# A change to a kernel

A Trainium2 kernel in raw Bass for eight cores. Each change is traced through the code before it is run; then its result is given, and at the end why.

## The inputs

From the reference program:

~~~python
kernel_name = 'mk_prb_d1_jaxref_2048_5a4065'
def setup_inputs(seed: int = 0):
    np.random.seed(seed)
    _w = jnp.asarray
    def _L0_attn_setup():
        import jax, jax.numpy as jnp
        import numpy as np
        NUM_HEADS = 16
        LN_EPS = 1e-05
        def _rope(x):
            S, D = (x.shape[-2], x.shape[-1])
            rot = D // 2
            inv_freq = 1.0 / 10000.0 ** (jnp.arange(0, rot, 2, dtype=jnp.float32) / rot)
            ang = jnp.arange(S, dtype=jnp.float32)[:, None] * inv_freq[None, :]
            ang = jnp.repeat(ang, 2, axis=-1)
            cos, sin = (jnp.cos(ang), jnp.sin(ang))
            xr, xp = (x[..., :rot], x[..., rot:])
            x1, x2 = (xr[..., 0::2], xr[..., 1::2])
            rot_half = jnp.stack((-x2, x1), axis=-1).reshape(xr.shape)
            xr = xr * cos + rot_half * sin
            return jnp.concatenate([xr, xp], axis=-1)
        key = jax.random.key(seed)
        k1, k2, k3 = jax.random.split(key, 3)
        B, S, D = (4, 2048, 2048)
        X = jax.random.normal(k1, (B, S, D), dtype=jnp.float32)
        ln_w = jnp.ones((D,), dtype=jnp.float32)
        ln_b = jnp.zeros((D,), dtype=jnp.float32)
        W_in = jax.random.normal(k2, (D, 3 * D), dtype=jnp.float32) * 0.02
        W_out = jax.random.normal(k3, (D, D), dtype=jnp.float32) * 0.02
        return {'X': X, 'ln_w': ln_w, 'ln_b': ln_b, 'W_in': W_in, 'W_out': W_out}
    _L0_attn_in = _L0_attn_setup()
    def _L0_ffn_setup():
        import jax, jax.numpy as jnp
        import numpy as np
        ZERO_POINT = 128.0
        def _dequant(wq, scale):
            return (wq.astype(jnp.float32) - ZERO_POINT) * scale[:, None]
        key = jax.random.key(seed)
        ks = jax.random.split(key, 7)
        H, I = (2048, 8192)
        B, S = (2, 2048)
        hidden_state = jax.random.normal(ks[0], (B, S, H), dtype=jnp.float32)
        gate_w = jax.random.randint(ks[1], (I, H), 0, 256, dtype=jnp.int32)
        up_w = jax.random.randint(ks[2], (I, H), 0, 256, dtype=jnp.int32)
        down_w = jax.random.randint(ks[3], (H, I), 0, 256, dtype=jnp.int32)
        gate_scale = jax.random.uniform(ks[4], (I,), dtype=jnp.float32) * 0.02
        up_scale = jax.random.uniform(ks[5], (I,), dtype=jnp.float32) * 0.02
        down_scale = jax.random.uniform(ks[6], (H,), dtype=jnp.float32) * 0.02
        return {'hidden_state': hidden_state, 'gate_w': gate_w, 'gate_scale': gate_scale, 'up_w': up_w, 'up_scale': up_scale, 'down_w': down_w, 'down_scale': down_scale}
    _L0_ffn_in = _L0_ffn_setup()
    _d = {
        "L0_attn_X": _L0_attn_in["X"],
        "L0_attn_ln_w": _L0_attn_in["ln_w"],
        "L0_attn_ln_b": _L0_attn_in["ln_b"],
        "L0_attn_W_in": _L0_attn_in["W_in"],
        "L0_attn_W_out": _L0_attn_in["W_out"],
        "L0_ffn_gate_w": _L0_ffn_in["gate_w"],
        "L0_ffn_gate_scale": _L0_ffn_in["gate_scale"],
        "L0_ffn_up_w": _L0_ffn_in["up_w"],
        "L0_ffn_up_scale": _L0_ffn_in["up_scale"],
        "L0_ffn_down_w": _L0_ffn_in["down_w"],
        "L0_ffn_down_scale": _L0_ffn_in["down_scale"],
    }
    _x0 = _d["L0_attn_X"]
    _d["L0_attn_X"] = jax.random.normal(jax.random.fold_in(jax.random.key(seed), 1), (4, 2048, 2048), dtype=_x0.dtype)
    del _x0
    return _d
~~~

## The kernel

This version passes the check below. Parts that the changes do not touch are left out, as marked.

~~~python
import math
from contextlib import ExitStack
import numpy as np
import ml_dtypes
import concourse.bass as bass
import concourse.mybir as mybir
from concourse.bass_utils import run_bass_kernel_spmd
F32 = mybir.dt.float32
BF16 = mybir.dt.bfloat16
AF = mybir.ActivationFunctionType
ALU = mybir.AluOpType
AX = mybir.AxisListType
BF = ml_dtypes.bfloat16
B, S, D, NH, DH, II = 4, 2048, 2048, 16, 128, 8192
ND = D // 128
NT = S // 128
NTO = 8
NI = II // 128
SCALE = 1.0 / math.sqrt(DH)
EPS = 1e-5
INV_D = 1.0 / D
def tiles_of(p):
# ... lines 23 to 32 stand in the diff
PLACE = [{t: i for i, t in enumerate(ts)} for ts in TILES]
TURNS = [[t for t in ts if t[0][1:] == "R"] for ts in TILES]
SQUARES = [("Q", 0, 0), ("Q", 1, 0), ("K", 0, 0), ("K", 1, 0), ("K", 0, 1), ("K", 1, 1)]
SQUARE_STEP = [20, 29, 39, 43, 47, 52]
NORM_STEP = [25, 28, 31, 35, 41, 42, 45, 46, 50, 51, 55, 58]
NORM_TURN = [False] * 4 + [True, False] * 3 + [True, True]
DEN_STEP = [5] * 7 + [7]
def plan_of(p):
    work = []
    for i, (kind, t) in enumerate(TILES[p]):
        work += [(0.5 if kind == "V" else 1.0, ("mm", i, c)) for c in range(ND)]
        if kind[1:] == "P":
# ... lines 45 to 52 left out
PLAN = [None] + [plan_of(p) for p in range(1, 8)]
EARLY = [0, 1, 2, 4, 5, 7]
FILL = [[] for _ in range(64)]
# ... lines 56 to 62 stand in the diff
        d = {}
        def din(name, shape, dtype):
            d[name] = nc.dram_tensor(name, shape, dtype, kind="ExternalInput").ap()
        din("xb", [S, D], F32)
        din("wip", [24, 128, 4096], F32)
# ... lines 68 to 71 left out
        din("cosp", [128, S], F32)
        din("sinp", [128, S], F32)
        din("lnwc", [128, ND], F32)
        din("lnbc", [128, ND], F32)
# ... lines 76 to 78 left out
        din("pmat", [128, 128], BF16)
        din("idf", [128, 128], F32)
        d["out"] = nc.dram_tensor("out", [NTO * 128, D], F32, kind="ExternalOutput").ap()
        d["xns"] = nc.dram_tensor("xns", [128, ND, 1024], BF16, kind="Internal").ap()
        d["ctxs"] = nc.dram_tensor("ctxs", [NH, 128, 1024], BF16, kind="Internal").ap()
        self.d = d
        def at(name, shape, dtype, offset):
            return nc.alloc_sbuf_tensor_at(name, shape, dtype, offset=offset)
# ... lines 87 to 89 left out
        self.ones_bb = at("ones_bb", [128, 128], BF16, c + 512)
        self.n128 = at("n128_r", [1, 512], BF16, c + 768)
        self.hsr = at("hsr", [1, 512], BF16, c + 1792)
        self.rstd = at("rstd_sb", [128, NT], F32, c + 2816)
        self.nmr = at("nmr_sb", [128, NT], F32, c + 2880)
        self.r1p = at("r1p", [128, NT], F32, c + 2944)
        self.eps_c = at("eps_c", [128, 1], F32, c + 3008)
        self.lnw = at("lnw_sb", [128, ND], F32, c + 3072)
        self.lnb = at("lnb_sb", [128, ND], F32, c + 3136)
        self.pm = at("pm_sb", [128, 128], BF16, c + 3200)
        self.idf = at("idf_sb", [128, 128], F32, c + 3456)
        self.ones_f = at("ones_f", [128, 128], F32, c + 3968)
        self.bst = at("bst", [128, 4, 4, 6], F32, c + 4480)
# ... lines 103 to 113 stand in the diff
        self.qm = at("qm", [128, 2], F32, c + 5632)
        self.km = at("km", [128, 2], F32, c + 5664)
        self.biasc = [at(f"biasc{i}", [128, 2], F32, c + 5696 + 32 * i) for i in range(2)]
        a = 22272
        self.xn2 = [at(f"xn2_{k}", [128, ND * 512], BF16, a + 16384 * k) for k in range(4)]
        self.cos = at("cos_sb", [128, S], F32, 87808)
        self.sin = at("sin_sb", [128, S], F32, 96000)
        self.k2 = [at(f"k2_{i}", [128, 2 * S], BF16, 104192 + 8192 * i) for i in range(2)]
        self.q2 = [at(f"q2_{i}", [128, 2 * 1024], BF16, 120576 + 4096 * i) for i in range(2)]
        self.v2 = [at(f"v2_{i}", [128, NT * 256], BF16, 128768 + 8192 * i) for i in range(2)]
        self.wbf = [at(f"wbf{i}", [128, 4096], BF16, 145152 + 8192 * i) for i in range(3)]
        self.wf32 = [at(f"wf32_{i}", [128, 512], F32, 169728 + 2048 * i) for i in range(4)]
# ... lines 126 to 136 left out
        self.xt = [at(f"xt{t}", [128, D], F32, o) for t, o in enumerate(xt_at)]
        self.xnst = [at("xnst0", [128, 8, 512], BF16, 136960), at("xnst1", [128, 8, 512], BF16, 218880)]
        self.bt = [at(f"bt{i}", [128, 128], F32, 202496 + 512 * i) for i in range(4)]
        self.ri = at("ri", [128, 512], F32, 206592)
# ... lines 141 to 146 left out
        self.xnfm = at("xnfm", [128, ND * 1024], BF16, 153344)
# ... lines 148 to 158 left out
        self.pst = b[2:6]
        self.psc = b[2:4]
        self.pcx = b[4:6]
        self.ptu = b[6]
        self.pmi = b[7]
        self.po = b[0:2]
# ... lines 165 to 171 stand in the diff
        self.s_mv = sem("s_mv")
# ... lines 173 to 180 stand in the diff
        self.s_bt = sem("s_bt")
        self.s_bT = sem("s_bT")
# ... lines 183 to 188 stand in the diff
        self.s_wc = sem("s_wc")
        self.s_pj = sem("s_pj")
        self.s_ev = sem("s_ev")
        self.s_tu = sem("s_tu")
        self.s_ta = sem("s_ta")
        self.s_ts = sem("s_ts")
# ... lines 195 to 197 left out
        self.s_nr = sem("s_nr")
# ... lines 199 to 218 left out
        self.s_r1p = sem("s_r1p")
# ... lines 220 to 237 left out
        self.nv = 0
        self.na = 0
    def evicted(self, p, tile):
        return 28 * p + PLACE[p][tile] + 1
    def turned(self, p, tile):
        return 6 * p + TURNS[p].index(tile) + 1
    def sync(self, e):
        d = self.d
        self.load_x(e, 0)
        for i, (name, dst) in enumerate([("lnwc", self.lnw), ("lnbc", self.lnb), ("idf", self.idf)]):
# ... lines 248 to 276 stand in the diff
                self.spill_ctx(e, 2 * g - 1)
            if g < 6:
                self.load_w(e, 3 * (g + 2))
            self.spill_ctx(e, 2 * g)
            if g < 6:
                self.load_w(e, 3 * (g + 2) + 1)
# ... lines 283 to 327 left out
                    self.load_ds(e, tg, fg)
        e.wait_ge(self.s_st, 16 * 32)
    def load_x(self, e, t):
# ... lines 331 to 341 stand in the diff
            e.dma_start(out=self.d["xns"][:, 8 * q:8 * q + 8, k * 512:(k + 1) * 512], in_=self.xnst[q][:, :, :]
                        ).then_inc(self.s_xd[q], 16)
# ... lines 344 to 365 left out
    def tensor(self, e):
        self.first_tensor(e)
        self.attn_tensor(e)
        self.out_tensor(e)
# ... lines 370 to 414 stand in the diff
        if c == 0 and n >= 2:
            e.wait_ge(self.s_ev, n - 1)
        if kind == "V":
            m = e.matmul(self.pj[n % 2][:, 0:256],
                         self.xn2[t // 4][:, c * 512 + (t % 4) * 128:c * 512 + (t % 4) * 128 + 128],
                         self.wbf[2][:, c * 256:c * 256 + 256], start=(c == 0), stop=(c == ND - 1))
        else:
            half = 128 if kind[1] == "P" else 0
            m = e.matmul(self.pj[n % 2][:, :],
                         self.wbf[0 if kind[0] == "Q" else 1][:, c * 256 + half:c * 256 + half + 128],
                         self.xn2[t][:, c * 512:c * 512 + 512], start=(c == 0), stop=(c == ND - 1))
        if c == ND - 1:
            m.then_inc(self.s_pj, 1)
    def turn_tensor(self, e, p, r):
        n = 6 * p + r
        e.wait_ge(self.s_ev, self.evicted(p, TURNS[p][r]))
        if p == 0 and r == 0:
            e.wait_ge(self.s_const[3], 16)
        if n:
            e.wait_ge(self.s_ts, n)
        if p and r == 0:
            e.wait_ge(self.s_nr, 12 * p)
        e.matmul(self.ptu[:, :], self.pm[:, :], self.rraw[n % 2][:, :], start=True, stop=True
                 ).then_inc(self.s_tu, 1)
# ... lines 439 to 445 stand in the diff
        elif NORM_TURN[j]:
            if j == 4:
                e.wait_ge(self.s_ts, 6 * p + 6)
            else:
                e.wait_ge(self.s_nr, 12 * p + (j if j == 11 else j - 1))
        elif j in (0, 5):
            e.wait_ge(self.s_rc, 4 * (p - 1) + (1 if j == 0 else 2))
        else:
            e.wait_ge(self.s_nr, 12 * p + (j if j < 4 else j - 1))
# ... lines 455 to 461 stand in the diff
            hh, qg, kb = s // 32, s // 16 % 2, s % 16
            if s == 0:
                e.wait_ge(self.s_ro, 6 * g + 6)
                e.wait_ge(self.s_ev, max(self.evicted(g, ("QP", 1)), self.evicted(g, ("KP", 3))))
# ... lines 466 to 472 stand in the diff
            if g < 7:
                p = g + 1
                for what in PLAN[p][s]:
                    if what[0] == "mm":
                        i, c = what[1:]
                        if c == 0 and TILES[p][i] == ("QR", 0):
                            e.wait_ge(self.s_wc, 24 * p + 8)
                        if c == 0 and TILES[p][i] == ("KR", 0):
                            e.wait_ge(self.s_wc, 24 * p + 16)
                        if c == 0 and TILES[p][i] == ("V", 0):
                            e.wait_ge(self.s_wc, 24 * p + 24)
                        self.proj_tensor(e, p, i, c)
                    elif what[0] == "turn":
                        self.turn_tensor(e, p, what[1])
                    else:
                        self.norm_tensor(e, p, what[1])
# ... lines 489 to 497 left out
    def context_tensor(self, e, m):
# ... lines 499 to 501 left out
        if m % 64 < 16:
            e.wait_ge(self.s_ev, self.evicted(g, ("V", kb)))
# ... lines 504 to 507 left out
    def den_tensor(self, e, u):
# ... lines 509 to 512 left out
        if u == 0:
            e.wait_ge(self.s_nr, 12)
        elif p < 8 and u % 4 in (1, 2):
            e.wait_ge(self.s_nr, 12 * p + (4 if u % 4 == 1 else 10))
# ... lines 517 to 531 left out
    def out_tensor(self, e):
# ... lines 533 to 544 left out
        for i in range(2, 32):
# ... lines 546 to 553 left out
            first = 14 if i < 8 else 0
# ... lines 555 to 562 left out
    def ffn_tensor(self, e):
        e.wait_ge(self.s_poe, 26)
        for tg in range(2):
            for ic in range(NI):
                isc, i2, sl = ic // 2, ic % 2, ic % 2
                n, par = tg * NI + ic, isc % 2
                for gate in (True, False):
# ... lines 570 to 577 left out
                    dst = self.pg[sl] if gate else self.pu[sl]
# ... lines 579 to 587 left out
            for fg in range(4):
                for pc in range(4):
# ... lines 590 to 596 left out
                    for tb in range(4):
# ... lines 598 to 606 left out
                        if pc == 3:
                            e.matmul(self.pd[tb][:, :], self.hsr[0:1, tb * 128:(tb + 1) * 128],
                                     self.n128[0:1, :], start=False, stop=True).then_inc(self.s_dt, 1)
    def hsum_tensor(self, e, tg, ic):
# ... lines 611 to 613 left out
        e.matmul(self.phs[:, :], self.ones_bb[:, :], self.hfm[:, ic * 512:(ic + 1) * 512],
                 start=(ic == 0), stop=(ic == NI - 1)).then_inc(self.s_hs, 1)
    def vmark(self, inst):
# ... lines 617 to 676 stand in the diff
            n = 16 * k + c
            if k and c % 8 == 0:
                e.wait_ge(self.s_xd[c // 8], 16)
            e.wait_ge(self.s_te, n + 1)
            e.tensor_mul(self.xnst[c // 8][:, c % 8, :], self.pst[n % 4][:, :], self.ri[:, :]
                         ).then_inc(self.s_tn, 1)
    def turn_vector(self, e, p, r):
        kind, t = TURNS[p][r]
        n = 6 * p + r
# ... lines 686 to 693 stand in the diff
        e.wait_ge(self.s_ts, n + 1)
        for h in range(2):
            m = e.tensor_add(dst[64 * h:64 * h + 64, h * size + t * 512:h * size + t * 512 + 512],
                             self.ra[n % 2][64 * h:64 * h + 64, :], self.rs[64 * h:64 * h + 64, :])
        m.then_inc(self.s_ro, 1)
    def norm_vector(self, e, p, j):
        kind, h, half = SQUARES[j // 2]
        o = (0 if kind == "Q" else 2 + 2 * half) + j % 2
        e.wait_ge(self.s_nm, 12 * p + j + 1)
        e.reduce_max(self.mx[:, h, o:o + 1], self.nbank(p, j)[:, :], axis=AX.X).then_inc(self.s_nr, 1)
    def bound_vector(self, e, p):
        e.wait_ge(self.s_nr, 12 * p + 12)
        self.vmark(e.reduce_max(self.qm[:, :], self.mx[:, :, 0:2], axis=AX.X))
        self.vmark(e.reduce_max(self.km[:, :], self.mx[:, :, 2:6], axis=AX.X))
        e.wait_ge(self.s_vself, self.nv)
        self.vmark(e.tensor_add(self.qm[:, :], self.qm[:, :], self.km[:, :]))
        e.wait_ge(self.s_vself, self.nv)
        if p >= 2:
            e.wait_ge(self.s_ex, 64 * (p - 1))
        e.tensor_scalar(self.biasc[p % 2][:, :], self.qm[:, :], -0.5 * SCALE, None, ALU.mult).then_inc(self.s_bi, 1)
# ... lines 714 to 738 left out
    def sum_vector(self, e, u, part):
# ... lines 740 to 750 left out
        if part == 2:
            e.wait_ge(self.s_sm, 3 * u + 3)
            self.vmark(e.tensor_add(t[:, 0:1024], t[:, 0:1024], t[:, 1024:2048]))
            e.wait_ge(self.s_vself, self.nv)
# ... lines 755 to 757 left out
    def scale_vector(self, e, u):
# ... lines 759 to 762 left out
        e.reciprocal(self.rb[:, :], self.pmi[:, :]).then_inc(self.s_rc, 1)
        e.wait_ge(self.s_rc, u + 1)
        e.wait_ge(self.s_av, 16 * u + 16)
        if g < 7:
            if g >= 2:
                e.wait_ge(self.s_cd[h % 2], 16 * (g - 1))
            dst, o = self.ctx[g % 2], h % 2 * 1024 + qg * 512
        else:
# ... lines 771 to 777 stand in the diff
                e.wait_ge(self.s_dt, 16 * tg)
            e.tensor_copy(self.hsr[:, :], self.phs[0:1, :]).then_inc(self.s_he, 1)
            for fg in range(4):
# ... lines 781 to 791 left out
                for t4 in range(4):
# ... lines 793 to 796 left out
                    if n == 0:
                        e.wait_ge(self.s_r1p, 1)
                    else:
                        e.wait_ge(self.s_ad, n)
                    e.tensor_scalar(self.sst[:, :], self.xst[:, :], self.r1p[:, t:t + 1], self.nmr[:, t:t + 1],
                                    ALU.mult, ALU.add).then_inc(self.s_ax, 1)
# ... lines 803 to 805 left out
    def amark(self, inst):
        inst.then_inc(self.s_aself, 1)
        self.na += 1
    def scalar(self, e):
        self.first_scalar(e)
        self.attn_scalar(e)
# ... lines 812 to 858 stand in the diff
        src = self.pj[n % 2]
        e.wait_ge(self.s_pj, n + 1)
        if kind == "V":
            if p >= 2:
                e.wait_ge(self.s_av, 64 * (p - 1))
            e.activation(self.v2[p % 2][:, t * 256:(t + 1) * 256], src[:, 0:256], AF.Copy).then_inc(self.s_ev, 1)
        elif kind[1] == "R":
            r = 6 * p + TURNS[p].index((kind, t))
            if r >= 2:
                e.wait_ge(self.s_tu, r - 1)
                e.wait_ge(self.s_ta, r - 1)
            e.activation(self.rraw[r % 2][:, :], src[:, :], AF.Copy).then_inc(self.s_ev, 1)
        else:
            dst, size = (self.q2[p % 2], 1024) if kind[0] == "Q" else (self.k2[p % 2], 2048)
            e.activation(dst[0:64, size + t * 512:size + t * 512 + 512], src[0:64, :], AF.Copy)
            e.activation(dst[64:128, t * 512:t * 512 + 512], src[64:128, :], AF.Copy).then_inc(self.s_ev, 1)
    def square_scalar(self, e, p, j):
        kind, h, half = SQUARES[j]
        if 6 * p + j:
            e.wait_ge(self.s_nm, 12 * p + 2 * j)
        e.wait_ge(self.s_ro, self.turned(p, (kind + "R", 2 * half + 1)))
        e.wait_ge(self.s_ev, self.evicted(p, (kind + "P", 2 * half + 1)))
        if kind == "Q":
            src = self.q2[p % 2][:, h * 1024:(h + 1) * 1024]
        else:
            src = self.k2[p % 2][:, h * 2048 + half * 1024:h * 2048 + half * 1024 + 1024]
        e.activation(self.sqb[:, :], src, AF.Square).then_inc(self.s_sq, 1)
    def attn_scalar(self, e):
        for n in range(64 * 8):
# ... lines 888 to 896 left out
            e.activation(self.ebig[:, kb * 512:kb * 512 + 512], self.psc[n % 2][:, :], AF.Exp,
                         bias=self.biasc[g % 2][:, hh:hh + 1], scale=SCALE).then_inc(self.s_ex, 1)
# ... lines 899 to 916 left out
    def ffn_scalar(self, e):
        d = self.d
        for tg in range(2):
            for ic in range(NI):
# ... lines 921 to 924 left out
                elif tg == 0:
                    e.wait_ge(self.s_woc, 64)
                elif tg:
                    e.wait_ge(self.s_ga, 16 * tg)
                e.activation(self.sgp[:, :], self.pg[sl][:, :], AF.Silu, scale=self.gsc[:, ic:ic + 1]
                             ).then_inc(self.s_sg, 1)
                e.wait_ge(self.s_u, n + 1)
                e.activation(self.sup[:, :], self.pu[sl][:, :], AF.Identity, scale=self.usc[:, ic:ic + 1]
                             ).then_inc(self.s_su, 1)
            for fg in range(4):
                for t4 in range(4):
# ... lines 936 to 939 left out
                                ).then_inc(self.s_xs, 16)
                    e.wait_ge(self.s_ad, n + 1)
# ... lines 942 to 959 stand in the diff
            p = g + 1
            for s in range(64):
                for what in PLAN[p][s]:
                    if what[0] == "turn":
                        self.turn_pool(e, p, what[1])
# ... lines 965 to 1001 left out
    def cast_part(self, e, j, q):
        p, w, n = j // 3, j % 3, 8 * j + q
        e.wait_ge(self.s_wl[n % 4], 16 * (n // 4 + 1))
# ... lines 1005 to 1021 stand in the diff
                     ).then_inc(self.s_ta, 1)
def build_program():
# ... lines 1024 to 1033 left out
def host_prep(inputs):
# ... lines 1035 to 1045 left out
    wip = np.empty((24, 128, 4096), np.float32)
# ... lines 1047 to 1066 left out
    shared = dict(
        wip=wip, wop=wop, gbp=gbp, ubp=ubp, dwp=dwp,
# ... lines 1069 to 1073 left out
        idf=np.eye(128, dtype=np.float32),
    )
    pm = np.zeros((128, 128), np.float32)
# ... lines 1077 to 1083 left out
    for c in range(8):
# ... lines 1085 to 1090 left out
        cos, sin = np.cos(ang2).T.astype(np.float32), np.sin(ang2).T.astype(np.float32)
# ... lines 1092 to 1106 left out
~~~

## The check

Each version is built for the chip and then run in the instruction-level simulator with its race detector on. The run must end, and the outputs must be finite and agree with the reference within bounds. A version can fail by a data race, a semaphore race, a deadlock, NaN or inf, wrong values, a read of memory that it has not written, or a refusal by the build. The simulator fills memory that was never written with NaN and refuses most reads of bytes that still belong to an earlier tile.

## Change 1, to the kernel above

~~~diff
--- before.py
+++ after.py
@@ -23,10 +23,8 @@
     if p:
         return ([(k + x, t) for k, n in (("Q", 2), ("K", 4)) for t in range(n) for x in "RP"]
                 + [("V", t) for t in range(16)])
-    out = []
-    for t in range(4):
-        if t < 2:
-            out += [("QR", t), ("QP", t)]
+    out = [(k + x, t) for k in "QK" for t in range(2) for x in "RP"] + [("V", t) for t in range(8)]
+    for t in (2, 3):
         out += [("KR", t), ("KP", t)] + [("V", 4 * t + i) for i in range(4)]
     return out
 TILES = [tiles_of(p) for p in range(8)]
@@ -56,7 +54,7 @@
 for _i in range(len(EARLY) * 14):
     FILL[24 + _i * 40 // (len(EARLY) * 14)].append((_i // 14, _i % 14))
 LATE = [8, 9] + EARLY + [3, 6] + list(range(10, 32))
-BATCHES = [[0], [1], [2], [3], [4, 5, 6, 7], [8, 9, 10, 11], [12, 13, 14, 15]]
+BATCHES = [(0, 1), (1, 2), (2, 3), (3, 4), (4, 6), (6, 8), (8, 10), (10, 12), (12, 14), (14, 16)]
 class Program:
     def __init__(self, nc, st):
         self.nc = nc
@@ -103,11 +101,10 @@
         self.mv = at("mv", [128, NT, 2], F32, c + 4864)
         self.lnv = at("lnv", [128, NT], F32, c + 4992)
         self.xst = at("xst0", [128, 512], F32, c + 3072)
-        self.rsq = at("rsq", [128, NT], F32, c + 5120)
-        self.v1 = at("v1", [128, NT], F32, c + 5184)
-        self.ln2 = at("ln2", [128, NT], F32, c + 5248)
-        self.r2 = at("r2", [128, NT], F32, c + 5312)
-        self.ir2 = at("ir2", [128, NT], F32, c + 5376)
+        self.sqa = at("sqa", [128, NTO], F32, c + 5120)
+        self.ln2 = at("ln2", [128, NTO], F32, c + 5248)
+        self.ngm = at("ngm", [128, NT], F32, c + 5312)
+        self.eps2_c = at("eps2_c", [128, 1], F32, c + 5376)
         self.sc = at("sc", [128, NT], F32, c + 5440)
         self.nm = at("nm", [128, NT], F32, c + 5504)
         self.mx = at("mx", [128, 2, 6], F32, c + 5568)
@@ -165,7 +162,8 @@
         self.pg, self.pu, self.pd = b[0:2], b[2:4], b[0:4]
         self.phs, self.sst = b[4], b[6]
         sem = lambda name: st.enter_context(nc.semaphore(name))
-        self.s_const = [sem(f"s_const{i}") for i in range(8)]
+        self.s_const = [sem(f"s_const{i}") for i in range(6)]
+        self.s_cs = [sem(f"s_cs{i}") for i in range(4)]
         self.s_vconst = sem("s_vconst")
         self.s_ldx = [sem(f"s_ldx{i}") for i in range(16)]
         self.s_bs = sem("s_bs")
@@ -173,8 +171,7 @@
         self.s_aself = sem("s_aself")
         self.s_vself = sem("s_vself")
         self.s_rs = sem("s_rs")
-        self.s_v1 = sem("s_v1")
-        self.s_r2 = sem("s_r2")
+        self.s_ng = sem("s_ng")
         self.s_sc = sem("s_sc")
         self.s_xha = sem("s_xha")
         self.s_xhp = sem("s_xhp")
@@ -183,6 +180,7 @@
         self.s_ri = sem("s_ri")
         self.s_tr = sem("s_tr")
         self.s_te = sem("s_te")
+        self.s_td = sem("s_td")
         self.s_tn = sem("s_tn")
         self.s_xd = [sem(f"s_xd{i}") for i in range(2)]
         self.s_wl = [sem(f"s_wl{i}") for i in range(4)]
@@ -248,29 +246,36 @@
             e.dma_start(out=dst[:, :], in_=d[name][:, :]).then_inc(self.s_const[i], 16)
         for t in (1, 2, 3):
             self.load_x(e, t)
-        self.load_w(e, 0)
-        for i, (name, dst) in enumerate([("pmat", self.pm), ("cosp", self.cos), ("sinp", self.sin)]):
-            e.dma_start(out=dst[:, :], in_=d[name][:, :]).then_inc(self.s_const[3 + i], 16)
+        self.load_turns(e, 0)
+        e.dma_start(out=self.pm[:, :], in_=d["pmat"][:, :]).then_inc(self.s_const[3], 16)
+        for q in range(4):
+            self.load_wpart(e, q)
+        self.load_x(e, 4)
+        for q in range(4, 8):
+            self.load_wpart(e, q)
+        for t in (5, 6, 7):
+            self.load_x(e, t)
+        self.spill_x(e, 0)
         self.load_w(e, 1)
-        for t in (4, 5, 6, 7):
-            self.load_x(e, t)
         self.load_w(e, 2)
-        e.wait_ge(self.s_tr, 16)
+        self.load_turns(e, 1)
         for t in (8, 9):
             self.load_x(e, t)
-        self.spill_x(e, 0)
         e.wait_ge(self.s_tr, 32)
-        for t in (10, 11, 12, 13):
+        for t in (10, 11):
             self.load_x(e, t)
         self.spill_x(e, 1)
-        e.wait_ge(self.s_xd[0], 32)
-        self.load_x(e, 14)
-        e.wait_ge(self.s_xd[1], 32)
-        self.load_x(e, 15)
+        for t in (12, 13):
+            self.load_x(e, t)
+        self.load_turns(e, 2)
+        for q in range(2):
+            e.wait_ge(self.s_xd[q], 32)
+            self.load_x(e, 14 + q)
+        self.load_turns(e, 3)
         self.load_w(e, 3)
         self.load_w(e, 4)
         for i, (name, dst) in enumerate([("gscp", self.gsc), ("uscp", self.usc)]):
-            e.dma_start(out=dst[:, :], in_=d[name][:, :]).then_inc(self.s_const[6 + i], 16)
+            e.dma_start(out=dst[:, :], in_=d[name][:, :]).then_inc(self.s_const[4 + i], 16)
         for g in range(7):
             self.load_w(e, 3 * (g + 1) + 2)
             if g:
@@ -331,11 +336,16 @@
         e.dma_start(out=self.xt[t][:, :], in_=self.d["xb"][t * 128:(t + 1) * 128, :]).then_inc(self.s_ldx[t], 16)
     def load_w(self, e, j):
         for q in range(8):
-            n = 8 * j + q
-            if n >= 4:
-                e.wait_ge(self.s_wc, n - 3)
-            e.dma_start(out=self.wf32[n % 4][:, :], in_=self.d["wip"][j, :, q * 512:(q + 1) * 512]
-                        ).then_inc(self.s_wl[n % 4], 16)
+            self.load_wpart(e, 8 * j + q)
+    def load_wpart(self, e, n):
+        if n >= 4:
+            e.wait_ge(self.s_wc, n - 3)
+        e.dma_start(out=self.wf32[n % 4][:, :], in_=self.d["wip"][n // 8, :, n % 8 * 512:(n % 8 + 1) * 512]
+                    ).then_inc(self.s_wl[n % 4], 16)
+    def load_turns(self, e, t):
+        for name, dst in (("cosp", self.cos), ("sinp", self.sin)):
+            e.dma_start(out=dst[:, t * 512:(t + 1) * 512], in_=self.d[name][:, t * 512:(t + 1) * 512]
+                        ).then_inc(self.s_cs[t], 16)
     def spill_x(self, e, k):
         for q in range(2):
             e.wait_ge(self.s_tn, 16 * k + 8 * q + 8)
@@ -370,45 +380,90 @@
         self.ffn_tensor(e)
     def first_tensor(self, e):
         e.wait_ge(self.s_const[2], 16)
-        e.wait_ge(self.s_vconst, 4)
-        for k in range(4):
-            if k < 2:
-                e.wait_ge(self.s_bt, 4 * k + 4)
-                if k:
-                    e.wait_ge(self.s_ri, k)
-                for i in range(4):
-                    m = e.transpose(self.pmi[:, i * 128:(i + 1) * 128], self.bt[i][:, :], self.idf[:, :])
-                m.then_inc(self.s_bT, 1)
-            if k == 0:
-                e.wait_ge(self.s_xha, 4)
-            else:
-                e.wait_ge(self.s_xhp, 4 * k)
+        e.wait_ge(self.s_vconst, 5)
+        self.chunks_tensor(e, 0, range(4))
+        self.bt_tensor(e, 0)
+        self.chunks_tensor(e, 0, range(4, ND))
+        self.ready_tensor(e, 0)
+        e.wait_ge(self.s_wc, 8)
+        self.pair_tensor(e, "Q", 0)
+        self.chunks_tensor(e, 1, range(4))
+        self.bt_tensor(e, 1)
+        self.chunks_tensor(e, 1, range(4, ND))
+        self.ready_tensor(e, 1)
+        self.pair_tensor(e, "Q", 1)
+        e.wait_ge(self.s_wc, 16)
+        self.pair_tensor(e, "K", 0)
+        self.pair_tensor(e, "K", 1)
+        e.wait_ge(self.s_wc, 24)
+        self.values_tensor(e, 0)
+        self.norm_tensor(e, 0, 0)
+        self.values_tensor(e, 1)
+        self.norm_tensor(e, 0, 1)
+        self.values_tensor(e, 2)
+        self.values_tensor(e, 3)
+        self.norm_tensor(e, 0, 2)
+        for c in range(ND):
+            self.chunks_tensor(e, 2, (c,))
+            self.values_tensor(e, 4 + c // 4, c % 4)
+            if c in (3, 11, 15):
+                self.norm_tensor(e, 0, {3: 3, 11: 4, 15: 5}[c])
+        self.ready_tensor(e, 2)
+        self.pair_tensor(e, "K", 2)
+        self.norm_tensor(e, 0, 6)
+        for c in range(ND):
+            self.chunks_tensor(e, 3, (c,))
+            self.values_tensor(e, 8 + c // 4, c % 4)
+            if c == 3:
+                self.norm_tensor(e, 0, 7)
+        self.ready_tensor(e, 3)
+        self.pair_tensor(e, "K", 3)
+        self.values_tensor(e, 12)
+        self.values_tensor(e, 13)
+        self.norm_tensor(e, 0, 8)
+        self.norm_tensor(e, 0, 9)
+        self.values_tensor(e, 14)
+        self.norm_tensor(e, 0, 10)
+        self.norm_tensor(e, 0, 11)
+        self.values_tensor(e, 15)
+    def bt_tensor(self, e, k):
+        e.wait_ge(self.s_bt, 4 * k + 4)
+        if k:
+            e.wait_ge(self.s_ri, k)
+        for i in range(4):
+            m = e.transpose(self.pmi[:, i * 128:(i + 1) * 128], self.bt[i][:, :], self.idf[:, :])
+        m.then_inc(self.s_bT, 1)
+    def chunks_tensor(self, e, k, cs):
+        if cs[0] == 0:
+            e.wait_ge(self.s_xha, 4 + 2 * k)
+            e.wait_ge(self.s_xhp, 1 + 2 * k)
+        for c in cs:
+            n = 16 * k + c
+            if n >= 4:
+                b = n - 4
+                if b < 32:
+                    e.wait_ge(self.s_te, b + 1)
+                    e.wait_ge(self.s_tn, b + 1)
+                elif b % 2 == 0:
+                    e.wait_ge(self.s_te, 32 + (b - 32) // 2 + 1)
+                else:
+                    e.wait_ge(self.s_td, (b - 32) // 2 + 1)
+            for i in range(4):
+                m = e.transpose(self.pst[n % 4][:, i * 128:(i + 1) * 128],
+                                self.xt[4 * k + i][:, c * 128:(c + 1) * 128], self.idf[:, :])
+            m.then_inc(self.s_tr, 1)
+    def ready_tensor(self, e, k):
+        e.wait_ge(self.s_te, 16 * (k + 1) if k < 2 else 32 + 8 * (k - 1))
+        if k >= 2:
+            e.wait_ge(self.s_td, 8 * (k - 1))
+    def pair_tensor(self, e, kind, t):
+        for x in "RP":
             for c in range(ND):
-                n = 16 * k + c
-                if n >= 4:
-                    e.wait_ge(self.s_te, n - 3)
-                    if n - 4 < 32:
-                        e.wait_ge(self.s_tn, n - 3)
-                for i in range(4):
-                    m = e.transpose(self.pst[n % 4][:, i * 128:(i + 1) * 128],
-                                    self.xt[4 * k + i][:, c * 128:(c + 1) * 128], self.idf[:, :])
-                m.then_inc(self.s_tr, 1)
-            for i, (kind, t) in enumerate(TILES[0]):
-                if (t // 4 if kind == "V" else t) != k:
-                    continue
-                if i in (0, 2, 4):
-                    e.wait_ge(self.s_wc, 4 * i + 8)
-                if i == 0 or (kind, t) in (("QR", 1), ("KR", 2), ("KR", 3)):
-                    e.wait_ge(self.s_te, 16 * k + 16)
-                for c in range(ND):
-                    self.proj_tensor(e, 0, i, c)
-                if kind[1:] == "P":
-                    self.turn_tensor(e, 0, TURNS[0].index((kind[0] + "R", t)))
-                if kind == "V" and t in (8, 9, 10, 11):
-                    for j in (2 * (t - 8), 2 * (t - 8) + 1):
-                        self.norm_tensor(e, 0, j)
-        for j in range(8, 12):
-            self.norm_tensor(e, 0, j)
+                self.proj_tensor(e, 0, PLACE[0][kind + x, t], c)
+        self.turn_tensor(e, 0, TURNS[0].index((kind + "R", t)))
+    def values_tensor(self, e, t, quarter=None):
+        for c in range(ND) if quarter is None else range(4 * quarter, 4 * quarter + 4):
+            self.proj_tensor(e, 0, PLACE[0]["V", t], c)
     def proj_tensor(self, e, p, i, c):
         kind, t = TILES[p][i]
         n = 28 * p + i
@@ -439,7 +494,11 @@
     def norm_tensor(self, e, p, j):
         e.wait_ge(self.s_sq, 6 * p + j // 2 + 1)
         if p == 0:
-            if j:
+            if j in (9, 11):
+                e.wait_ge(self.s_ts, 6)
+            if j >= 9:
+                e.wait_ge(self.s_nr, j - 1)
+            elif j:
                 e.wait_ge(self.s_nr, j)
             else:
                 e.wait_ge(self.s_ri, 2)
@@ -455,7 +514,7 @@
         e.matmul(self.nbank(p, j)[:, :], self.ones_bb[:, :], self.sqb[:, (j % 2) * 512:(j % 2) * 512 + 512],
                  start=True, stop=True).then_inc(self.s_nm, 1)
     def nbank(self, p, j):
-        return self.ptu if p and NORM_TURN[j] else self.pmi
+        return self.ptu if (NORM_TURN[j] if p else j in (9, 11)) else self.pmi
     def attn_tensor(self, e):
         for n in range(64 * 8):
             g, s = n // 64, n % 64
@@ -466,7 +525,7 @@
             if n >= 2:
                 e.wait_ge(self.s_ex, n - 1)
             else:
-                e.wait_ge(self.s_te, 64)
+                self.ready_tensor(e, 3)
             e.matmul(self.psc[n % 2][:, :], self.k2[g % 2][:, hh * 2048 + kb * 128:hh * 2048 + (kb + 1) * 128],
                      self.q2[g % 2][:, hh * 1024 + qg * 512:hh * 1024 + qg * 512 + 512],
                      start=True, stop=True).then_inc(self.s_ms, 1)
@@ -617,60 +676,80 @@
         inst.then_inc(self.s_vself, 1)
         self.nv += 1
     def vector(self, e):
-        for dst, val in ((self.ones_bb, 1.0), (self.ones_f, 1.0), (self.n128, -128.0), (self.eps_c, EPS)):
+        for dst, val in ((self.ones_bb, 1.0), (self.ones_f, 1.0), (self.n128, -128.0), (self.eps_c, EPS),
+                         (self.eps2_c, EPS * EPS)):
             e.memset(dst[:, :], val).then_inc(self.s_vconst, 1)
         self.first_vector(e)
         self.attn_vector(e)
         self.ffn_vector(e)
     def first_vector(self, e):
-        e.wait_ge(self.s_vconst, 4)
-        for b in range(4):
-            self.stats_vector(e, b)
+        e.wait_ge(self.s_vconst, 5)
+        for t in range(4):
+            self.stats_vector(e, t)
+        self.bt_vector(e, 0)
         self.rows_vector(e, 0)
+        self.stats_vector(e, 4)
+        self.stats_vector(e, 5)
         self.turn_vector(e, 0, 0)
-        self.stats_vector(e, 4)
+        self.stats_vector(e, 6)
+        self.stats_vector(e, 7)
+        self.bt_vector(e, 1)
+        self.rows_vector(e, 1)
         self.turn_vector(e, 0, 1)
-        self.rows_vector(e, 1)
+        self.stats_vector(e, 8)
         self.turn_vector(e, 0, 2)
-        self.stats_vector(e, 5)
+        self.stats_vector(e, 9)
         self.turn_vector(e, 0, 3)
+        self.norm_vector(e, 0, 0)
+        self.stats_vector(e, 10)
+        self.norm_vector(e, 0, 1)
+        self.stats_vector(e, 11)
+        self.norm_vector(e, 0, 2)
+        e.wait_ge(self.s_const[0], 16)
+        e.wait_ge(self.s_const[1], 16)
+        self.odd_vector(e, 2, (1, 3))
+        self.norm_vector(e, 0, 3)
+        self.odd_vector(e, 2, (5, 7, 9, 11))
+        self.norm_vector(e, 0, 4)
+        self.stats_vector(e, 12)
+        self.odd_vector(e, 2, (13, 15))
+        self.norm_vector(e, 0, 5)
+        self.stats_vector(e, 13)
         self.turn_vector(e, 0, 4)
-        self.stats_vector(e, 6)
-        for j in range(8):
-            self.norm_vector(e, 0, j)
+        self.norm_vector(e, 0, 6)
+        self.stats_vector(e, 14)
+        self.stats_vector(e, 15)
+        self.odd_vector(e, 3, (1, 3))
+        self.norm_vector(e, 0, 7)
+        self.odd_vector(e, 3, (5, 7, 9, 11, 13, 15))
         self.turn_vector(e, 0, 5)
         for j in range(8, 12):
             self.norm_vector(e, 0, j)
         self.bound_vector(e, 0)
-    def stats_vector(self, e, b):
-        ts = BATCHES[b]
-        lo, hi = ts[0], ts[-1] + 1
-        for t in ts:
-            e.wait_ge(self.s_ldx[t], 16)
-            if t >= 4:
-                e.wait_ge(self.s_mv, t - 3)
-            for q in range(4):
-                m = e.bn_stats(self.bst[:, t % 4, q, :], self.xt[t][:, q * 512:(q + 1) * 512])
-            m.then_inc(self.s_bs, 1)
-            e.wait_ge(self.s_bs, t + 1)
-            e.bn_aggr(self.mv[:, t, :], self.bst[:, t % 4, :, :]).then_inc(self.s_mv, 1)
-        e.wait_ge(self.s_rs, b + 1)
-        self.vmark(e.tensor_mul(self.rsq[:, lo:hi], self.rstd[:, lo:hi], self.rstd[:, lo:hi]))
-        e.wait_ge(self.s_vself, self.nv)
-        e.tensor_mul(self.v1[:, lo:hi], self.rsq[:, lo:hi], self.mv[:, lo:hi, 1]).then_inc(self.s_v1, 1)
-        e.wait_ge(self.s_r2, b + 1)
-        self.vmark(e.tensor_mul(self.sc[:, lo:hi], self.rstd[:, lo:hi], self.r2[:, lo:hi]))
-        e.scalar_tensor_tensor(self.nmr[:, lo:hi], self.mv[:, lo:hi, 0], -1.0, self.rstd[:, lo:hi],
-                               ALU.mult, ALU.mult)
-        e.wait_ge(self.s_vself, self.nv)
-        e.scalar_tensor_tensor(self.nm[:, lo:hi], self.mv[:, lo:hi, 0], -1.0, self.sc[:, lo:hi],
-                               ALU.mult, ALU.mult).then_inc(self.s_sc, 1)
-        for t in ts:
-            if t < NTO:
-                if t >= 4:
-                    e.wait_ge(self.s_bT, 1)
-                e.tensor_scalar(self.bt[t % 4][:, :], self.ones_f[:, :], self.ir2[:, t:t + 1], None, ALU.mult
-                                ).then_inc(self.s_bt, 1)
+    def stats_vector(self, e, t):
+        e.wait_ge(self.s_ldx[t], 16)
+        if t >= 4:
+            e.wait_ge(self.s_mv, t - 3)
+        for q in range(4):
+            m = e.bn_stats(self.bst[:, t % 4, q, :], self.xt[t][:, q * 512:(q + 1) * 512])
+        m.then_inc(self.s_bs, 1)
+        e.wait_ge(self.s_bs, t + 1)
+        e.bn_aggr(self.mv[:, t, :], self.bst[:, t % 4, :, :]).then_inc(self.s_mv, 1)
+        e.wait_ge(self.s_mv, t + 1)
+        e.tensor_scalar(self.ngm[:, t:t + 1], self.mv[:, t, 0:1], -1.0, None, ALU.mult).then_inc(self.s_ng, 1)
+    def bt_vector(self, e, k):
+        e.wait_ge(self.s_rs, k + 1)
+        if k:
+            e.wait_ge(self.s_bT, k)
+        for t in range(4 * k, 4 * k + 4):
+            e.tensor_scalar(self.bt[t % 4][:, :], self.ones_f[:, :], self.rstd[:, t:t + 1], self.sqa[:, t:t + 1],
+                            ALU.mult, ALU.mult).then_inc(self.s_bt, 1)
+    def odd_vector(self, e, k, cs):
+        for c in cs:
+            n = 16 * k + c
+            e.wait_ge(self.s_tr, n + 1)
+            e.tensor_scalar(self.xn2[k][:, c * 512:(c + 1) * 512], self.pst[n % 4][:, :], self.lnw[:, c:c + 1],
+                            self.lnb[:, c:c + 1], ALU.mult, ALU.add).then_inc(self.s_td, 1)
     def rows_vector(self, e, k):
         e.wait_ge(self.s_ri, k + 1)
         for c in range(ND):
@@ -686,8 +765,8 @@
         e.wait_ge(self.s_tu, n + 1)
         if n:
             e.wait_ge(self.s_ro, n)
-        else:
-            e.wait_ge(self.s_const[5], 16)
+        if p == 0:
+            e.wait_ge(self.s_cs[t], 32)
         e.tensor_mul(self.rs[:, :], self.ptu[:, :], self.sin[:, t * 512:(t + 1) * 512]).then_inc(self.s_ts, 1)
         dst, size = (self.q2[p % 2], 1024) if kind[0] == "Q" else (self.k2[p % 2], 2048)
         e.wait_ge(self.s_ta, n + 1)
@@ -771,7 +850,8 @@
             dst, o = self.ctxf, h * 1024 + qg * 512
         e.tensor_mul(dst[:, o:o + 512], self.pcx[u % 2][:, :], self.rb[:, :]).then_inc(self.s_cx, 1)
     def ffn_vector(self, e):
-        e.tensor_scalar(self.r1p[:, :], self.rstd[:, :], 1.0, None, ALU.add).then_inc(self.s_r1p, 1)
+        e.tensor_scalar(self.r1p[:, 0:NTO], self.rstd[:, 0:NTO], 1.0, None, ALU.add)
+        e.tensor_mul(self.nmr[:, 0:NTO], self.ngm[:, 0:NTO], self.rstd[:, 0:NTO]).then_inc(self.s_r1p, 1)
         for tg in range(2):
             e.wait_ge(self.s_hs, tg * NI + NI)
             if tg:
@@ -812,47 +892,101 @@
         self.out_scalar(e)
         self.ffn_scalar(e)
     def first_scalar(self, e):
-        e.wait_ge(self.s_vconst, 4)
-        for b in range(4):
-            self.stats_scalar(e, b)
-            e.wait_ge(self.s_sc, b + 1)
-            e.activation(self.xt[b][:, :], self.xt[b][:, :], AF.Identity, bias=self.nm[:, b:b + 1],
-                         scale=self.sc[:, b:b + 1]).then_inc(self.s_xha, 1)
+        e.wait_ge(self.s_vconst, 5)
+        for t in range(4):
+            self.scale_scalar(e, t)
+            self.row_scalar(e, t, 2048 if t < 3 else 1024)
+        self.dev_scalar(e, 0)
         e.wait_ge(self.s_const[0], 16)
         e.wait_ge(self.s_const[1], 16)
-        for k in range(4):
-            if k < 2:
-                e.wait_ge(self.s_bT, k + 1)
-                if k:
-                    e.wait_ge(self.s_tn, 16 * k)
-                e.activation(self.ri[:, :], self.pmi[:, :], AF.Copy).then_inc(self.s_ri, 1)
-            for c in range(ND):
-                n = 16 * k + c
-                e.wait_ge(self.s_tr, n + 1)
-                e.activation(self.xn2[k][:, c * 512:(c + 1) * 512], self.pst[n % 4][:, :], AF.Identity,
-                             bias=self.lnb[:, c:c + 1], scale=self.lnw[:, c:c + 1]).then_inc(self.s_te, 1)
-            for i, (kind, t) in enumerate(TILES[0]):
-                if (t // 4 if kind == "V" else t) != k:
-                    continue
-                self.evict_scalar(e, 0, i)
-                if kind == "KP" and k < 3:
-                    self.stats_scalar(e, 4 + k)
-                if kind == "V" and t in (7, 8, 9, 10):
-                    self.square_scalar(e, 0, t - 7)
+        self.chunks_scalar(e, 0, range(4))
+        self.ri_scalar(e, 0)
+        self.chunks_scalar(e, 0, range(4, ND))
+        self.made_scalar(e, "QR", 0)
+        self.made_scalar(e, "QP", 0)
+        self.scale_scalar(e, 4)
+        self.row_scalar(e, 4, 2048)
+        self.scale_scalar(e, 5)
+        self.row_scalar(e, 6, 2048)
+        self.dev_scalar(e, 1)
+        self.chunks_scalar(e, 1, range(4))
+        self.ri_scalar(e, 1)
+        self.chunks_scalar(e, 1, range(4, ND))
+        self.made_scalar(e, "QR", 1)
+        self.made_scalar(e, "QP", 1)
+        self.made_scalar(e, "KR", 0)
+        self.made_scalar(e, "KP", 0)
+        self.scale_scalar(e, 6)
+        self.row_scalar(e, 8, 2048)
+        self.made_scalar(e, "KR", 1)
+        self.made_scalar(e, "KP", 1)
+        self.square_scalar(e, 0, 0)
+        self.made_scalar(e, "V", 0)
+        self.made_scalar(e, "V", 1)
+        self.scale_scalar(e, 7)
+        self.row_scalar(e, 10, 2048)
+        self.made_scalar(e, "V", 2)
+        self.square_scalar(e, 0, 1)
+        self.made_scalar(e, "V", 3)
+        self.chunks_scalar(e, 2, (0, 2))
+        self.made_scalar(e, "V", 4)
+        self.chunks_scalar(e, 2, (4, 6))
+        self.made_scalar(e, "V", 5)
+        self.square_scalar(e, 0, 2)
+        self.chunks_scalar(e, 2, (8, 10))
+        self.made_scalar(e, "V", 6)
+        self.chunks_scalar(e, 2, (12, 14))
+        self.made_scalar(e, "V", 7)
+        self.square_scalar(e, 0, 3)
+        self.scale_scalar(e, 8)
+        self.row_scalar(e, 12, 2048)
+        self.made_scalar(e, "KR", 2)
+        self.made_scalar(e, "KP", 2)
+        self.scale_scalar(e, 9)
+        self.row_scalar(e, 14, 2048)
+        for q in range(4):
+            self.chunks_scalar(e, 3, (4 * q, 4 * q + 2))
+            self.made_scalar(e, "V", 8 + q)
+        self.made_scalar(e, "KR", 3)
+        self.made_scalar(e, "KP", 3)
         self.square_scalar(e, 0, 4)
+        self.made_scalar(e, "V", 12)
+        self.made_scalar(e, "V", 13)
         self.square_scalar(e, 0, 5)
-    def stats_scalar(self, e, b):
-        ts = BATCHES[b]
-        lo, hi = ts[0], ts[-1] + 1
+        self.made_scalar(e, "V", 14)
+        self.made_scalar(e, "V", 15)
+    def scale_scalar(self, e, b):
+        lo, hi = BATCHES[b]
         e.wait_ge(self.s_mv, hi)
-        self.amark(e.activation(self.lnv[:, lo:hi], self.mv[:, lo:hi, 1], AF.Ln, bias=self.eps_c[:, :]))
+        self.amark(e.activation(self.lnv[:, lo:hi], self.mv[:, lo:hi, 1], AF.Ln, bias=self.eps2_c[:, :], scale=1.0 + EPS))
         e.wait_ge(self.s_aself, self.na)
-        e.activation(self.rstd[:, lo:hi], self.lnv[:, lo:hi], AF.Exp, scale=-0.5).then_inc(self.s_rs, 1)
-        e.wait_ge(self.s_v1, b + 1)
-        self.amark(e.activation(self.ln2[:, lo:hi], self.v1[:, lo:hi], AF.Ln, bias=self.eps_c[:, :]))
+        e.activation(self.sc[:, lo:hi], self.lnv[:, lo:hi], AF.Exp, scale=-0.5).then_inc(self.s_sc, 1)
+    def row_scalar(self, e, t, size):
+        e.wait_ge(self.s_sc, t + 1 if t < 4 else 3 + t // 2)
+        e.wait_ge(self.s_ng, t + 1)
+        self.amark(e.activation(self.nm[:, t:t + 1], self.sc[:, t:t + 1], AF.Identity, scale=self.ngm[:, t:t + 1]))
         e.wait_ge(self.s_aself, self.na)
-        e.activation(self.ir2[:, lo:hi], self.ln2[:, lo:hi], AF.Exp, scale=0.5)
-        e.activation(self.r2[:, lo:hi], self.ln2[:, lo:hi], AF.Exp, scale=-0.5).then_inc(self.s_r2, 1)
+        e.activation(self.xt[t][:, 0:size], self.xt[t][:, 0:size], AF.Identity, bias=self.nm[:, t:t + 1],
+                     scale=self.sc[:, t:t + 1]).then_inc(self.s_xha, 1)
+    def dev_scalar(self, e, k):
+        lo, hi = 4 * k, 4 * k + 4
+        self.amark(e.activation(self.ln2[:, lo:hi], self.mv[:, lo:hi, 1], AF.Ln, bias=self.eps_c[:, :]))
+        e.activation(self.sqa[:, lo:hi], self.lnv[:, lo:hi], AF.Exp, scale=0.5)
+        e.wait_ge(self.s_aself, self.na)
+        e.activation(self.rstd[:, lo:hi], self.ln2[:, lo:hi], AF.Exp, scale=-0.5).then_inc(self.s_rs, 1)
+    def ri_scalar(self, e, k):
+        e.wait_ge(self.s_bT, k + 1)
+        if k:
+            e.wait_ge(self.s_tn, 16 * k)
+        e.activation(self.ri[:, :], self.pmi[:, :], AF.Copy).then_inc(self.s_ri, 1)
+    def chunks_scalar(self, e, k, cs):
+        for c in cs:
+            n = 16 * k + c
+            e.wait_ge(self.s_tr, n + 1)
+            e.activation(self.xn2[k][:, c * 512:(c + 1) * 512], self.pst[n % 4][:, :], AF.Identity,
+                         bias=self.lnb[:, c:c + 1], scale=self.lnw[:, c:c + 1]).then_inc(self.s_te, 1)
+    def made_scalar(self, e, kind, t):
+        self.evict_scalar(e, 0, PLACE[0][kind, t])
     def evict_scalar(self, e, p, i):
         kind, t = TILES[p][i]
         n = 28 * p + i
@@ -942,18 +1076,22 @@
                     e.dma_start(out=d["out"][t * 128:(t + 1) * 128, fg * 512:(fg + 1) * 512],
                                 in_=self.acc[:, t * D + fg * 512:t * D + fg * 512 + 512]).then_inc(self.s_st, 16)
     def gpsimd(self, e):
+        self.row_pool(e, 3, 1024)
         self.cast_pool(e, 0)
+        self.row_pool(e, 5, 0)
+        self.turn_pool(e, 0, 0)
+        self.row_pool(e, 7, 0)
         self.cast_pool(e, 1)
-        self.turn_pool(e, 0, 0)
-        self.rows_pool(e, 1)
         self.cast_pool(e, 2)
         self.turn_pool(e, 0, 1)
         self.turn_pool(e, 0, 2)
+        self.row_pool(e, 9, 0)
         self.turn_pool(e, 0, 3)
-        self.rows_pool(e, 2)
+        self.row_pool(e, 11, 0)
+        self.row_pool(e, 13, 0)
+        self.row_pool(e, 15, 0)
+        self.turn_pool(e, 0, 4)
         self.cast_pool(e, 3)
-        self.turn_pool(e, 0, 4)
-        self.rows_pool(e, 3)
         self.turn_pool(e, 0, 5)
         self.cast_pool(e, 4)
         for g in range(7):
@@ -1005,17 +1143,17 @@
         if q == 0 and p:
             e.wait_ge(self.s_pj, self.evicted(p - 1, (("QP", 1), ("KP", 3), ("V", 15))[w]))
         e.tensor_copy(self.wbf[w][:, q * 512:(q + 1) * 512], self.wf32[n % 4][:, :]).then_inc(self.s_wc, 1)
-    def rows_pool(self, e, k):
-        e.wait_ge(self.s_sc, 4 + k)
-        for t in range(4 * k, 4 * k + 4):
-            e.tensor_scalar(self.xt[t][:, :], self.xt[t][:, :], self.sc[:, t:t + 1], self.nm[:, t:t + 1],
-                            ALU.mult, ALU.add).then_inc(self.s_xhp, 1)
+    def row_pool(self, e, t, first):
+        e.wait_ge(self.s_sc, t + 1 if t < 4 else 3 + t // 2)
+        e.wait_ge(self.s_ng, t + 1)
+        e.tensor_scalar(self.xt[t][:, first:], self.xt[t][:, first:], self.ngm[:, t:t + 1], self.sc[:, t:t + 1],
+                        ALU.add, ALU.mult).then_inc(self.s_xhp, 1)
     def turn_pool(self, e, p, r):
         kind, t = TURNS[p][r]
         n = 6 * p + r
         e.wait_ge(self.s_ev, self.evicted(p, (kind, t)))
-        if n == 0:
-            e.wait_ge(self.s_const[4], 16)
+        if p == 0:
+            e.wait_ge(self.s_cs[t], 32)
         if n >= 2:
             e.wait_ge(self.s_ro, n - 1)
         e.tensor_mul(self.ra[n % 2][:, :], self.rraw[n % 2][:, :], self.cos[:, t * 512:(t + 1) * 512]
~~~

### Trace

1. Hunks in order.
 - `tiles_of(0)`: new order QR0 QP0 QR1 QP1 KR0 KP0 KR1 KP1 V0-7 KR2 KP2 V8-11 KR3 KP3 V12-15, 28 tiles.
 - `BATCHES`: ten (lo, hi) pairs.
 - Buffers: `rsq`, `v1`, `r2`, `ir2` go; `sqa`, `ngm`, `eps2_c` come; `ln2` shrinks.
 - Semaphores: `s_const` 8 to 6; `s_cs` x4, `s_ng`, `s_td` added; `s_v1`, `s_r2` dropped.
 - `sync`: loads reordered, cos/sin in four parts, explicit `s_tr` 16 wait dropped.
 - `first_tensor`: written out in helpers; `pst` release split between `s_te` and `s_td`.
 - `norm_tensor`/`nbank`: p=0 j 9 and 11 use `ptu`.
 - `vector`: per-tile stats, `bt_vector`, `odd_vector`; `nmr` made in `ffn_vector`.
 - `scalar`: new statistics and row scaling. `gpsimd`: `row_pool` per odd row.

2. Do projections and evictions agree in order? Tensor issues Q0, Q1, K0, K1, V0-7, K2, V8-11, K3, V12-15. Scalar's `made_scalar` calls follow the same sequence, so `s_ev` reaches n+1 at tile n. `proj_tensor` waits `s_ev, n - 1` on two banks. The counts fit.

3. Layout: `xst` covers c+3072 to c+5120. `sqa` is c+5120 to 5152, `ln2` 5248 to 5280, `ngm` 5312 to 5376, `eps2_c` 5376 to 5380, `sc` from 5440. No printed overlap, and `ngm` survives until `nmr` reads it.

4. Is the dropped `e.wait_ge(self.s_tr, 16)` needed before x8 and x9 load? `spill_x(e, 0)` now stands earlier and waits `s_tn` 16. `rows_vector` waits `s_te, n + 1` per chunk, and scalar waits `s_tr, n + 1` before that. Thus `s_tn` 16 implies `s_tr` 16. Loads 10 and 11 keep the 32 wait; 14 and 15 keep their `s_xd` waits. Closed.

5. Does `s_cs[t]` mix two DMAs? Cos and sin each add 16 and every reader waits 32, which is both full increments. The Trainium skill says only the full count means the data landed; 32 is that count for both. Closed.

6. `pst` release: n=36 gives b=32, even, `s_te` 33, the first k=2 even chunk. n=37 gives b=33, `s_td` 1. n=52 gives b=48, `s_te` 41; n=63 gives b=59, `s_td` 14. `ready_tensor(3)` waits `s_te` 48 and `s_td` 16, all chunks. Correct. Vector waits `s_const[0]` and `[1]` before reading `lnw` and `lnb`.

7. Row counts. Scalar rows 0-3 (row 3 only 0:1024), then 4, 6, 8, 10, 12, 14; pool row 3 from 1024, then 5, 7, ..., 15. For k=0 the waits are `s_xha` 4 and `s_xhp` 1; k=1: 6 and 3; k=3: 10 and 7. They match. The in-place write follows `s_ng, t + 1`, which follows `bn_aggr`, which follows the `bn_stats` reads. `s_sc` for t=4 is 5, for t=14 it is 10, matching `BATCHES` indices 4 and 9.

8. Arithmetic. The old scale was 1/sqrt(var+eps) times 1/sqrt(var/(var+eps)+eps), equal to 1/sqrt(var(1+eps)+eps²). The new Ln uses scale `1.0 + EPS` and bias `eps2_c`, then Exp with -0.5: the same. `bt` is `rstd*sqa`, the old `ir2`. The values agree.

9. Norm banks for p=0. j=9 waits `s_ts` 6 (last turn read of `ptu`) and `s_nr` 8; j=10 waits `s_nr` 9, so j=8's read of `pmi` is over; j=11 waits 10, so j=9's read of `ptu` is over. Closed.

10. `s_const` now has six entries, with gscp and uscp at 4 and 5. No printed line waits for them, so nothing is settled there.

11. Do the four queues progress? Up to k=2: scalar's `scale_scalar(e, 7)` needs `s_mv` 12, from `stats_vector` 11. That stands after `norm_vector(e, 0, 1)`, which needs only square 0, V0 and V1. Scalar has already passed square 0 and evicted V1 by then. Pool reaches row 9, turn 3 and row 11, with `s_ng` 12 available. Chunk 32 gets `s_xha` 8 and `s_xhp` 5. This stretch runs.

12. Is the next stretch as free? Pool after row 11 holds, in order, `self.row_pool(e, 13, 0)`, `self.row_pool(e, 15, 0)`, `self.turn_pool(e, 0, 4)`. Row 13 waits `s_sc` 9 and `s_ng` 14. Vector gives `s_ng` 14 in `stats_vector(e, 13)`, and scalar gives `s_sc` 9 in `scale_scalar(e, 8)` once `s_mv` is 14. Row 13 runs.

13. Row 15 waits `s_sc` 3+7=10 and `s_ng` 16. `s_ng` 16 comes from `stats_vector(e, 15)` alone. `s_sc` 10 comes from `scale_scalar(e, 9)`, whose batch (14, 16) waits `s_mv` 16, also from tile 15.

14. Vector's queue at that point reads `stats_vector(e, 13)`, `turn_vector(e, 0, 4)`, `norm_vector(e, 0, 6)`, `stats_vector(e, 14)`, `stats_vector(e, 15)`. In `turn_vector`, n = 4 and `e.wait_ge(self.s_ta, n + 1)` asks for 5. `s_ta` rises by one per `turn_pool`; turns 0-3 make 4. The fifth is turn 4, which sits behind row 15 in pool's queue.

15. Could one side pass the other? The Trainium skill describes the vector queue as strict FIFO. A Pool core begins a later instruction only after its share of the earlier one, and a wait on the issuing stream holds what follows. The loop is closed: vector at `s_ta` 5, pool at `s_ng` 16, with tile 15's statistics behind vector's wait. Scalar also stops in `scale_scalar(e, 9)` at `s_mv` 16 while `s_mv` is 14. The cycle does not depend on timing.

16. Forecast: tile order, counts, layout, values and bank reuse hold where printed. The `s_const` entries 4 and 5 stay open. The printed queues contain a certain cycle at turn 4 and row 15, met on every schedule, so the run should stop there without ending.

Verdict before the run: it deadlocks (chance of passing: 3 in 100).

### Result

The version deadlocked.

~~~text
DeadlockException: Deadlock detected!
simulate(): machine quiescent with 5 timeline(s) still parked — deadlock:
  Core 0: DVE waits for PL, PL waits for ACT, ACT waits for DVE.
  Core 0: DVE is stuck at I-15718 (EventSemaphore, just before kernel.py:775): s_ta (Sem153) is 4 and must be >= 5. PL I-20893 (TensorTensor, kernel.py:1159) would add 1, but comes 6 instructions after I-20887, where PL is stuck; 43 more instructions would add to it.
  Core 0: PL is stuck at I-20887 (EventSemaphore, just before kernel.py:1149): s_sc (Sem133) is 9 and must be >= 10. ACT I-17518 (Activation, kernel.py:963) would add 1, but comes 3 instructions after I-17515, where ACT is stuck.
  Core 0: ACT is stuck at I-17515 (EventSemaphore, just before kernel.py:961): s_mv (Sem128) is 14 and must be >= 16. DVE I-15731 (BNStatsAggregate, kernel.py:737) would add 1, but comes 13 instructions after I-15718, where DVE is stuck; 1 more instruction would add to it.
  Core 0: PE is stuck at I-1651 (EventSemaphore, just before kernel.py:452): s_xha (Sem134) is 9 and must be >= 10. ACT I-17523 (Activation, kernel.py:969) would add 1, but comes 8 instructions after I-17515, where ACT is stuck.
  Core 0: SP is stuck at I-240 (EventSemaphore, just before kernel.py:343): s_wc (Sem149) is 24 and must be >= 25. PL I-20896 (TensorCopy, kernel.py:1145) would add 1, but comes 9 instructions after I-20887, where PL is stuck; 167 more instructions would add to it.
~~~

## Trying a fix

Steps 13 to 15 found it: DVE's `s_ta` 4 of 5, PL's `s_sc` 9 of 10 and ACT's `s_mv` 14 of 16 form that cycle; PE and SP only follow. The repair must put `turn_pool(e, 0, 4)` before row 15, keeping vector's order.

~~~diff
--- before.py
+++ after.py
@@ -1090,6 +1090,6 @@
         self.row_pool(e, 11, 0)
         self.row_pool(e, 13, 0)
+        self.turn_pool(e, 0, 4)
         self.row_pool(e, 15, 0)
-        self.turn_pool(e, 0, 4)
         self.cast_pool(e, 3)
         self.turn_pool(e, 0, 5)
~~~

Turn 4 needs the evicted `KR` 2, `s_cs[2]` 32 and `s_ro` 3, none of which depends on row 15. Vector then reaches tile 15's statistics, scalar gives `s_sc` 10, and row 15 brings `s_xhp` to 7. Turn 5 and `cast_pool(e, 3)` keep their order, and their printed waits close. No count or buffer changes. The remaining risk is a later fault, such as a race in left-out lines, that the deadlock hid. Chance of passing: 86 in 100.

The patched version passed the check.

The run confirms that the swap breaks the ring and that no fault hidden behind it fails the check; the patched version was not run on a chip. It cures the fault with no wait added, and the change stays whole. "The repair must put" is too strong: making tiles 14 and 15's statistics before `turn_vector(e, 0, 4)` would also break the ring by the printed waits, untested.

## Why change 1 failed

The deciding rule comes from the code: each queue takes its waits in program order, and the three waits need each other. Before the change, `self.turn_pool(e, 0, 4)` stood ahead of `self.rows_pool(e, 3)`, so no late row could hold that turn back. Nothing depends on timing, so a chip would hang too (not run); the Trainium skill's page on debugging hangs names unsatisfiable semaphore waits as a cause.

The trace in hindsight. The forecast was right. Steps 13 and 14 decided it.

Step 15 is false in one detail, "pool at `s_ng` 16". `row_pool` waits `s_sc` first, and the message has PL stuck there. Scalar's stop in `scale_scalar(e, 9)` is therefore a link of the reported ring, not an additional stop; the `s_ng` wait would come next and is equally unmet.

Step 10 left open the `s_const` entries 4 and 5, for which no printed line waits. The patched version passed the check, which closes that doubt for the simulator. Step 3's "No printed overlap" is true only of the new and resized buffers: `xst`, at c+3072 to c+5120, lies over `lnw`, `lnb`, `pm`, `idf`, `ones_f`, `bst`, `mv` and `lnv`, as it did before the change. Step 5's "every reader waits 32" holds for the turns of p = 0 only: both waits stand under `if p == 0:`, and the later turns rely on those earlier waits in the same queues.

To carry over. When per-tile work is interleaved by hand over several in-order queues, follow each wait to its producer and list what stands before that producer in its own queue. Here a Pool row that needs late statistics stood ahead of the turn that the vector queue needed before making them.
